# A change to a kernel

A Trainium2 kernel in raw Bass. Each change is traced through the code before it is run; then its result is given, and at the end why.

## The kernel

This version passes the check below. Parts that the changes do not touch are left out, as marked.

~~~python
from contextlib import ExitStack
import concourse.bass as bass
from concourse import mybir
F32 = mybir.dt.float32
BF16 = mybir.dt.bfloat16
I32 = mybir.dt.int32
ALU = mybir.AluOpType
ACT = mybir.ActivationFunctionType
AX_X = mybir.AxisListType.X
P = 128
T = 26
W = 112
R = 32
# ... lines 14 to 29 stand in the diff
    return CHUNKS[first][0], sum(CHUNKS[last])
def need(eng, sem, count):
    if not isinstance(count, int) or count > 0:
        eng.wait_ge(sem, count)
def opening(k):
    return isinstance(k, int) and k == 0
def repeat(eng, n, body):
# ... lines 37 to 40 left out
def phases(eng, iters, start, body):
    body(0, 0)
    for lo, hi, late in ((1, start, 0), (start, min(start + 1, iters), 1), (start + 1, iters, 2)):
        if lo < hi:
            with eng.Fori(lo, hi) as k:
                body(k, late)
class Marks:
    def __init__(self, sem, *names):
        self.sem, self.names = sem, names
    def of(self, ins):
        ins.then_inc(self.sem, 1)
# ... lines 52 to 63 stand in the diff
        for q in range(width):
            beside(k, late, q)
            for lag, stage in plan:
                if q >= lag:
                    stage(k, q - lag)
                elif not opening(k):
# ... lines 70 to 77 stand in the diff
                stage(iters - 1, width + q - lag)
def chunk(q):
    t0, nt = CHUNKS[q % NC_]
    return q // NC_, q % NC_, t0, nt
def gnn_kernel(nc, a, out):
    NPAD, C = a["x_rows"].shape
    N = a["nodes"]
    E = a["edges"]
    S = slabs_of(E)
    ITERS = S // U
    STEP = NODE_TILES * P
    STEPS = NPAD // STEP
    TILES = NPAD // P
    EPAD = S * T * P
    C1 = C + 1
    D = a["ea_nat"].shape[0]
    KW = a["w_hid0"].shape[0]
# ... lines 95 to 101 stand in the diff
    with ctx:
        def sb(name, shape, dt=F32, where=ctx):
            return where.enter_context(nc.sbuf_tensor(name, shape, dt))
        stage = [0]
        def pools(where, **banks):
            stage[0] += 1
            return {n: [where.enter_context(nc.psum_tensor(f"ps{stage[0]}_{n}{i}", [P, 512], F32)) for i in range(k)]
                    for n, k in banks.items()}
        class Sems(dict):
            def __init__(self, where, block):
                self.where, self.block = where, block
            def __missing__(self, n):
                self[n] = self.where.enter_context(nc.semaphore(f"{self.block}_{n}"))
                return self[n]
        sums = sb("sums", [C1, NPAD])
        rel = sb("rel", [P, S * T])
        head_i = sb("head_i", [1, HEADS], I32)
        base_i = sb("base_i", [1, S], I32)
        base_all = sb("base_all", [P, S])
        fits = sb("fits", [1, 1], I32)
        ident = sb("ident", [P, P])
        node_row = sb("node_row", [P, P])
        first = sb("first", [P, TILES])
# ... lines 125 to 129 left out
        w_hid1 = sb("w_hid1", [KE + 1, C + R], BF16)
        w_e0 = sb("w_e0", [C1, C])
# ... lines 132 to 152 left out
        q_rows = nc.dram_tensor("q_rows", (NPAD, C), F32, kind="Internal").ap()
        w_parts = nc.dram_tensor("w_parts", (4, EPAD), BF16, kind="Internal").ap()
        ea_parts = nc.dram_tensor("ea_parts", (3 * D + 1, EPAD), BF16, kind="Internal").ap()
        nf_rows = nc.dram_tensor("nf_rows", (NPAD, C), F32, kind="Internal").ap()
        w_hid0_rows = nc.dram_tensor("w_hid0_rows", (KW, C), BF16, kind="Internal").ap()
        near = nc.dram_tensor("near", (S, T * P), BF16, kind="Internal").ap()
        def chain(eng, sem):
            count = [0]
            def go(ins):
                count[0] += 1
                ins.then_inc(sem, 1)
                return count[0]
            def done():
                eng.wait_ge(sem, count[0])
# ... lines 167 to 174 left out
        with ExitStack() as st:
# ... lines 176 to 185 left out
            due = sb("due", [1, S], F32, st)
# ... lines 187 to 197 left out
            block = st.enter_context(nc.Block())
            @block.sync
            def _(sp):
# ... lines 201 to 212 left out
            def _(act):
                act.dma_start(w_parts[3:4, :], a["is_edge"]).then_inc(s["ones"], 16)
                act.dma_start(ea_parts[3 * D:3 * D + 1, :], a["is_edge"]).then_inc(s["ones"], 16)
                act.wait_ge(s["ones"], 32)
            @block.tensor
            def _(pe):
# ... lines 219 to 223 left out
            def _(v):
# ... lines 225 to 256 left out
                v.wait_ge(s["near"], 16)
# ... lines 258 to 262 left out
                v.tensor_copy(near_b[:], near_f[:]).then_inc(s["near"], 16)
# ... lines 264 to 276 left out
        def edge_pass(name, table, y=None, split_edges=False, stats=False, last=False):
            K = KE + 1 if last else KW
            HC = C + R if last else C
            M = C1 if last else C
            with ExitStack() as st:
# ... lines 282 to 288 stand in the diff
                part0 = [sb(f"{name}_part0_{i}", [P, CH * C1], BF16, st) for i in range(NC_)]
                part1 = [sb(f"{name}_part1_{i}", [P, CH * C1], BF16, st) for i in range(2)]
                part2 = [sb(f"{name}_part2_{i}", [P, CH * C1], BF16, st) for i in range(2)]
                hot = [sb(f"{name}_hot{i}", [P, CH * P], BF16, st) for i in range(2)]
# ... lines 293 to 299 stand in the diff
                    tot = sb("tot", [P, 2 * C], F32, st)
                    mom = sb("mom", [P, 2 * C], F32, st)
                    var = sb("var", [P, C], F32, st)
# ... lines 303 to 309 stand in the diff
                    xs = sb("xs", [P, NODE_TILES * C], F32, st)
                    xt = sb("xt", [C1, STEP], F32, st)
                    parts_y = sb("parts_y", [P, NODE_TILES * 6], F32, st)
                    mv_y = sb("mv_y", [P, NODE_TILES * 2], F32, st)
                    rstd = sb("rstd", [P, NODE_TILES], F32, st)
                    shift = sb("shift", [P, NODE_TILES], F32, st)
                    nf = sb("nf", [P, NODE_TILES * C], F32, st)
# ... lines 317 to 322 left out
                if split_edges:
# ... lines 324 to 331 left out
                    hid_p = [sb(f"hid_p{i}", [KE, C], BF16, st) for i in range(3)]
                    hid_t = sb("hid_t", [KE, C], F32, st)
                    tail_f = sb("tail_f", [KE + 1, R], F32, st)
                    hid_loads = [(hid_f[0], a["w_hid0"]), (hid_f[1], a["w_hid1"]), (pick[0], a["pick0"]),
                                 (pick[1], a["pick1"]), (tail_f, a["tail"])]
                ps = pools(st, hid=2, pre=2, win=2, **(dict(feat=1, node=1) if stats else dict(f=1, tot=1) if last else dict(node=1)))
                s = Sems(st, name)
# ... lines 339 to 370 stand in the diff
                    act.wait_ge(s["hid"], n + 1)
                    need(act, s["pre"], free)
                    act.activation(hid[b][0:C, 0:nt * P], ps["hid"][b][0:C, 0:nt * P], ACT.Relu).then_inc(s["rhid"], 1)
                def relu_features(act, q, b, n, free):
                    nt = CHUNKS[q % NC_][1]
                    act.wait_ge(s["f"], n + 1)
                    need(act, s["bn"], free)
                    act.activation(feat[b][:, 0:nt * P], ps["feat"][0][0:C, 0:nt * P], ACT.Relu).then_inc(s["rf"], 1)
                def tiles_of(x, nt, stride):
                    return x[:].rearrange("p (t c) -> p t c", c=stride)[:, 0:nt, 0:C]
                def relu_message(act, j, q, b, n, free, part_free):
                    t0, nt = CHUNKS[q % NC_]
                    m3 = got[j][:, t0 * C:(t0 + nt) * C].rearrange("p (t c) -> p t c", c=C)
                    act.wait_ge(s["add"], n + 1)
# ... lines 385 to 387 left out
                    act.activation(tiles_of(part0[q % NC_], nt, C1), m3, ACT.Relu).then_inc(s["part0"], 1)
                def subtract_first(v, q, b, n, free):
                    nt = CHUNKS[q % NC_][1]
                    v.wait_ge(s["part0"], n + 1)
# ... lines 392 to 394 left out
                def second_part(act, q, b, n, free):
# ... lines 396 to 398 left out
                    act.copy(tiles_of(part1[b], nt, C1), tiles_of(rem[b], nt, C)).then_inc(s["part1"], 1)
                def third_part(v, q, b, n, free):
                    nt = CHUNKS[q % NC_][1]
                    v.wait_ge(s["part1"], n + 1)
                    need(v, s["seg"], free)
                    v.tensor_tensor(tiles_of(part2[b], nt, C1), tiles_of(rem[b], nt, C), tiles_of(part1[b], nt, C1),
                                    ALU.subtract).then_inc(s["part2"], 1)
                def sum_window(pe, bank, hot_b, width, parts, t, start, stop):
                    for i, part in enumerate(parts):
                        mm = pe.matmul(bank[0:M, 0:width], part[:, t * C1:t * C1 + M], hot_b[:, t * width:(t + 1) * width],
                                       start=start and i == 0, stop=stop and i == 2)
                    return mm
# ... lines 411 to 415 left out
                def batch_statistics(v, slab, q, b, n):
# ... lines 417 to 421 left out
                    v.bn_stats(parts[:, c * 6:(c + 1) * 6], feat[b][:, 0:nt * P]).then_inc(s["bn"], 1)
                    if c == NC_ - 1:
# ... lines 424 to 426 left out
                        v.bn_aggr(mv1[:], parts[:]).then_inc(s["flush"], 1)
                        v.wait_ge(s["flush"], slab + 1)
                        v.tensor_copy(slab_mv[:, bass.ds(slab * 2, 2)], mv1[:]).then_inc(s["keep"], 1)
                def add_gathered(v, j, q, b, n, inc=True):
                    t0, nt = CHUNKS[q % NC_]
                    v.wait_ge(s["pre"], n + 1)
                    at = got[j][:, t0 * C:(t0 + nt) * C]
                    ins = v.tensor_tensor(at, at, ps["pre"][b][:, 0:nt * C], ALU.add)
                    return ins.then_inc(s["add"], 1) if inc else ins
                def add_squares(v, q, b, n):
# ... lines 437 to 439 left out
                    v.tensor_tensor(sumsq[:, 0:nt * C], sumsq[:, 0:nt * C], sq[b][:, 0:nt * C], ALU.add).then_inc(s["sumsq"], 1)
                def prepare(v):
# ... lines 442 to 451 left out
                        go(v.memset(none[:], -3e38))
                        go(v.memset(zeros[:], 0.0))
                        for x in acc:
                            go(v.memset(x[:], 0.0))
                        done()
# ... lines 457 to 464 stand in the diff
                        v.wait_ge(s["wf"], 16)
                        split(go, done, v, w_f[:], [x[:] for x in w_p])
                        go(v.memset(w_hid1[:], 0.0))
                        go(v.memset(sums[C:C1, :], 0.0))
                        v.wait_ge(s["hf"], 16 * len(hid_loads))
                        for x, m, to in ((hid_f[0], pick[0], w_hid0[:]), (hid_f[1], pick[1], w_hid1[0:KE, 0:C])):
                            K = x.shape[0]
# ... lines 472 to 483 left out
                    v.sem_inc(s["step"], 1)
# ... lines 485 to 504 left out
                def norm_nodes(v):
# ... lines 506 to 518 left out
                    v.wait_ge(s["root"], 1)
                    go(v.reciprocal(var[:], var[:]))
                    done()
                    go(v.tensor_tensor(node_g[:], var[:], gb_node[:, 0:C], ALU.mult))
                    done()
                    go(v.tensor_tensor(var[:], mom[:, 0:C], node_g[:], ALU.mult))
# ... lines 525 to 531 stand in the diff
                on_dve = Marks(s["n_dve"], *(("rows",) if split_edges else ("scaled", "added") if last else
                                             ("y", "stat0", "stat1", "aggr0", "aggr1", "recip", "shift", "x0", "x1",
                                              "nf0", "nf1", "acc0", "acc1")))
                def node_cols(i):
                    return bass.ds(i * STEP, STEP)
                def node_y(i):
                    return y[:, bass.ds(i * (NODE_TILES * C), NODE_TILES * C)]
# ... lines 539 to 541 left out
                def load_features(sp, i):
                    sp.wait_ge(s["step"], i + 1)
                    sp.nop(nofuse=True)
                    sp.dma_start(nf_in[:].rearrange("p (t c) -> p t c", c=C),
                                 nf_rows[node_cols(i), :].rearrange("(t p) c -> p t c", p=P)).then_inc(s["n_in"], 16)
                def first_layer(i):
                    nc.tensor.wait_ge(s["step"], i + 1)
# ... lines 549 to 553 left out
                def turn_cols(i):
                    on_act.wait(nc.tensor, "sums", i)
                    for t in range(NODE_TILES):
                        mm = nc.tensor.transpose(ps["node"][0][:, t * C:(t + 1) * C], cols[:, t * P:(t + 1) * P], ident[0:C, 0:C])
                    on_pe.of(mm)
                def second_rows(i):
                    on_act.wait(nc.tensor, "z", i)
                    for t in range(NODE_TILES):
                        mm = nc.tensor.matmul(ps["node"][0][:, t * C:(t + 1) * C], z[:, t * P:(t + 1) * P], w_conv[l][1][:],
                                              start=True, stop=True)
                    on_pe.of(mm)
                def turn_x2(i):
                    on_dve.wait(nc.tensor, "x1", i)
                    for t in range(NODE_TILES):
                        mm = nc.tensor.transpose(ps["node"][0][0:C, t * P:(t + 1) * P], xs[:, t * C:(t + 1) * C], ident[:])
                    on_pe.of(mm)
                def message_products(i):
                    on_act.wait(nc.tensor, "xt", i)
                    for t in range(NODE_TILES):
                        mm = nc.tensor.matmul(ps["node"][0][:, t * 2 * C:(t + 1) * 2 * C], xt[:, t * P:(t + 1) * P],
                                              w_wide[:, 0:2 * C], start=True, stop=True)
                    on_pe.of(mm)
                def node_products(i):
                    on_act.wait(nc.tensor, "pq", i)
                    for t in range(NODE_TILES):
                        mm = nc.tensor.matmul(ps["node"][0][:, t * C:(t + 1) * C], xt[:, t * P:(t + 1) * P],
                                              w_wide[:, 2 * C:3 * C], start=True, stop=True)
                    on_pe.of(mm)
                def relu_z(i):
                    on_pe.wait(nc.scalar, "a", i)
                    on_act.of(nc.scalar.activation(z[0:C, :], ps["node"][0][0:C, 0:STEP], ACT.Relu, bias=b_conv[l][0][:]))
                def clear_sums(i):
# ... lines 586 to 594 left out
                def root_y(i):
                    on_dve.wait(nc.scalar, "aggr1", i)
                    on_act.of(nc.scalar.activation(rstd[:], mv_y[:].rearrange("p (t m) -> p m t", m=2)[:, 1, :], ACT.Sqrt, bias=eps[:]))
                def copy_x2(i):
# ... lines 599 to 602 left out
                def store_pq(i):
# ... lines 604 to 610 left out
                def square_nf(i):
# ... lines 612 to 615 left out
                def copy_rows(i):
                    on_pe.wait(nc.vector, "turn", i)
                    on_dve.of(nc.vector.tensor_copy(rows_out[:], ps["node"][0][:, 0:NODE_TILES * C]))
                def residual(i):
# ... lines 620 to 631 left out
                def layer_norm(i):
# ... lines 633 to 642 left out
                def relu_nf(i):
# ... lines 644 to 648 left out
                def add_nf(i):
# ... lines 650 to 654 left out
                def end_step(i):
# ... lines 656 to 658 left out
                    v.sem_inc(s["step"], 1)
                def add_features(i):
                    v = nc.vector
                    v.wait_ge(s["n_in"], 16 * (i + 1))
                    at = nf_in[:].rearrange("p (t c) -> p t c", c=C)
                    on_dve.of(v.tensor_tensor(at, at, node_g[:].unsqueeze(1).to_broadcast([P, NODE_TILES, C]), ALU.mult))
                    on_dve.wait(v, "scaled", i)
                    on_dve.of(v.tensor_tensor(node_y(i), node_y(i), nf_in[:], ALU.add))
                    on_dve.wait(v, "added", i)
                    v.sem_inc(s["step"], 1)
                def node_stages(eng):
                    if last:
                        return [(3, add_features)] if eng is nc.vector else []
                    if split_edges:
                        return {nc.tensor: [(4, first_layer), (6, second_cols), (8, turn_cols)],
                                nc.scalar: [(5, relu_z), (7, relu_cols), (10, store_h1)],
                                nc.vector: [(9, copy_rows), (13, end_step)]}[eng]
                    return {nc.tensor: [(4, first_layer), (6, second_rows), (10, turn_x2), (12, message_products), (Q, node_products)],
                            nc.scalar: [(5, relu_z), (5, clear_sums), (8, root_y), (11, copy_x2), (13, store_pq), (Q + 2, square_nf)],
                            nc.vector: [(7, residual), (9, layer_norm), (Q + 1, relu_nf), (Q + 3, add_nf), (Q + 3, end_step)]}[eng]
                def node_steps(eng, lo, summed):
                    if eng is nc.sync:
                        if last:
                            if lo < STEPS:
                                with eng.Fori(lo, STEPS) as i:
                                    load_features(eng, i)
                        return
                    if eng is nc.gpsimd:
                        return
                    stages = node_stages(eng)
                    if eng is nc.tensor and not last:
                        for sem, count in summed:
                            eng.wait_ge(sem, count)
                        eng.nop(nofuse=True)
                    if stages and lo < STEPS:
                        with eng.Fori(lo, STEPS) as i:
# ... lines 695 to 720 stand in the diff
                        if split_edges:
                            load_piece(sp, k)
# ... lines 723 to 728 stand in the diff
                        if split_edges:
                            store_parts(sp, k)
                    phases(sp, ITERS, START, body)
                    if split_edges:
                        sp.wait_ge(s["init"], 1)
                        sp.dma_start(w_hid0_rows, w_hid0[:]).then_inc(s["whid"], 16)
                        sp.wait_ge(s["whid"], 16)
                        sp.wait_ge(s["eout"], 48 * ITERS)
                def load_piece(sp, k):
# ... lines 738 to 740 left out
                    sp.dma_start(e_f[:].rearrange("p (d i) -> p d i", d=D),
                                 a["ea_nat"][:, :, bass.ds(k * PIECE, PIECE)].rearrange("d p i -> p d i")).then_inc(s["ef"], 16)
# ... lines 743 to 761 left out
                def gpsimd_windows(gp):
                    def body(k):
                        for j in range(U):
                            for g, (_, end) in enumerate(GROUPS):
                                if not opening(k):
                                    gp.wait_ge(s["part0"], Q * (k - 1) + NC_ * j + end + 1)
                                if g == 0:
                                    gp.wait_ge(s[f"idx{j}"], 16 * (k + 1))
                                gp.nop(nofuse=True)
                                for t in range(*group_tiles(g)):
                                    gp.indirect_dma_start(got[j][:, t * C:(t + 1) * C], None, table,
                                                          bass.IndirectOffsetOnAxis(idx[j][:, t:t + 1], 0)
                                                          ).then_inc(s[f"got{j}{g}"], 16)
                    repeat(gp, ITERS, body)
# ... lines 776 to 788 stand in the diff
                        need(pe, s["add"], left(k, q))
# ... lines 790 to 813 stand in the diff
                    plan = [(0, lambda k, q: relu_hidden(act, q, q % 2, Q * k + q, left(k, q)))]
                    if stats:
                        plan += [(0, lambda k, q: relu_features(act, q, q % 2, Q * k + q, left(k, q)))]
                    def message(k, q):
                        part_free = Q * k + q - NC_ + 1
                        relu_message(act, chunk(q)[0], q, q % 2, Q * k + q, left(k, q), part_free)
# ... lines 820 to 824 left out
                def vector_windows(v):
                    def near_rows(k, q):
                        nt = chunk(q)[3]
                        v.wait_ge(s["hid"], Q * k + q + 1)
                        need(v, s["pre"], left(k, q))
                        v.tensor_scalar(hid[q % 2][C:C + R, 0:nt * P], ps["hid"][q % 2][C:C + R, 0:nt * P],
                                        0.0, None, ALU.is_equal).then_inc(s["hot_t"], 1)
                    def add_window(k, q):
                        j, c, _, _ = chunk(q)
# ... lines 834 to 843 stand in the diff
                        v.tensor_tensor(hot[q % 2][:, 0:nt * W].rearrange("p (t w) -> p t w", w=W),
                                        node_row[:, 0:W].unsqueeze(1).to_broadcast([P, nt, W]),
                                        rel[:, bass.ds((k * U + j) * T + t0, nt)].unsqueeze(2).to_broadcast([P, nt, W]),
                                        ALU.is_equal).then_inc(s["hot"], 1)
                    def add_rows(k, q):
                        j, c, _, _ = chunk(q)
                        for g, (start, _) in enumerate(GROUPS):
                            if c == start:
                                t0, t1 = group_tiles(g)
                                v.wait_ge(s[f"got{j}{g}"], 16 * (t1 - t0) * (k + 1))
                        add_gathered(v, j, q, q % 2, Q * k + q)
# ... lines 855 to 864 stand in the diff
                             (4, add_window), (2, one_hot)]
                    if stats:
                        plan += [(0, lambda k, q: batch_statistics(v, k * U + chunk(q)[0], q, q % 2, Q * k + q))]
                    plan += [(1, add_rows)]
                    if last:
                        plan += [(2, lambda k, q: add_squares(v, q, q % 2, Q * k + q))]
# ... lines 871 to 873 left out
                def sync_general(sp):
                    if split_edges:
# ... lines 876 to 883 left out
                        sp.wait_ge(s["eout"], 48 * ITERS)
                    def body(k):
                        if not opening(k):
                            sp.wait_ge(s["slab"], k)
# ... lines 888 to 891 left out
                def gpsimd_general(gp):
                    def body(k):
# ... lines 894 to 898 left out
                        for t in range(T):
                            gp.indirect_dma_start(got[0][:, t * C:(t + 1) * C], None, table,
                                                  bass.IndirectOffsetOnAxis(idx[0][:, t:t + 1], 0)).then_inc(s["got00"], 16)
                            if last:
                                gp.indirect_dma_start(got[1][:, t * C:(t + 1) * C], None, q_rows,
                                                      bass.IndirectOffsetOnAxis(q_idx[:, t:t + 1], 0)).then_inc(s["got10"], 16)
                    repeat(gp, S, body)
                def tensor_general(pe):
                    def body(k):
                        pe.wait_ge(s["row0"], ROWS * (k + 1))
                        if stats:
                            pe.wait_ge(s["srow0"], 48 * (k + 1))
                        for c, (t0, nt) in enumerate(CHUNKS):
# ... lines 912 to 917 left out
                            for t in range(nt):
                                mm = pe.matmul(ps["pre"][0][:, t * C:(t + 1) * C], hid[0][0:C if last else C1, t * P:(t + 1) * P],
                                               (w_e1 if last else w_e0)[:], start=True, stop=True)
                            mm.then_inc(s["pre"], 1)
                            pe.wait_ge(s["part2"], n + 1)
                            pe.nop(nofuse=True)
                            with pe.Fori(0, NW) as w:
                                pe.wait_ge(s["hot"], n * NW + w + 1)
                                for t in range(nt):
                                    mm = sum_window(pe, ps["win"][0], hot[0], P, (part0[c], part1[0], part2[0]), t,
                                                    t == 0, t == nt - 1)
                                mm.then_inc(s["win1"], 1)
# ... lines 930 to 943 left out
                def vector_general(v):
                    if split_edges:
                        repeat(v, ITERS, lambda k: split_piece(v, k))
                    def body(k):
                        need(v, s["slab"], k)
                        v.tensor_scalar(dst[:], rel[:, bass.ds(k * T, T)], base_all[:, bass.ds(k, 1)], None,
                                        ALU.add).then_inc(s["dst"], 1)
# ... lines 951 to 953 left out
                        for c, (t0, nt) in enumerate(CHUNKS):
                            n = k * NC_ + c
                            if last:
                                v.wait_ge(s["hid"], n + 1)
# ... lines 958 to 960 left out
                            if c == 0:
                                v.wait_ge(s["got00"], 16 * T * (k + 1))
                            if last:
                                if c == 0:
                                    v.wait_ge(s["got10"], 16 * T * (k + 1))
                                at = got[0][:, t0 * C:(t0 + nt) * C]
                                v.tensor_tensor(at, at, got[1][:, t0 * C:(t0 + nt) * C], ALU.add).then_inc(s["qadd"], 1)
                                v.wait_ge(s["qadd"], 2 * n + 1)
                                at3 = at.rearrange("p (t c) -> p t c", c=C)
                                v.tensor_tensor(at3, at3, c_all[:].unsqueeze(1).to_broadcast([P, nt, C]), ALU.add).then_inc(s["qadd"], 1)
# ... lines 971 to 974 left out
                            with v.Fori(0, NW) as w:
# ... lines 976 to 978 left out
                                v.tensor_tensor(hot[0][:, 0:nt * P].rearrange("p (t w) -> p t w", w=P),
                                                node_row[:].unsqueeze(1).to_broadcast([P, nt, P]),
                                                off[:, 0:nt].unsqueeze(2).to_broadcast([P, nt, P]),
                                                ALU.is_equal).then_inc(s["hot"], 1)
                                v.wait_ge(s["win1"], n * NW + w + 1)
                                at = sums[0:M, bass.ds(w * P, P)]
                                v.tensor_tensor(at, at, ps["win"][0][0:M, 0:P], ALU.add).then_inc(s["win0"], 1)
                                v.wait_ge(s["win0"], n * NW + w + 1)
                            if last:
                                add_squares(v, c, 0, n)
                        v.drain().then_inc(s["slab"], 1)
                    repeat(v, S, body)
                def both(eng, windows, general):
# ... lines 992 to 998 stand in the diff
                @block.sync
                def _(sp):
                    if split_edges:
                        sp.dma_start(w_f[:], a["w_nat"].rearrange("o p i -> (o p) i")).then_inc(s["wf"], 16)
                        for to, src in hid_loads:
                            sp.dma_start(to[:], src).then_inc(s["hf"], 16)
# ... lines 1005 to 1010 left out
                    if stats:
                        sp.wait_ge(s["step"], STEPS + 1)
                        sp.dma_start(p_rows[NPAD - 1:NPAD, :], none[:]).then_inc(s["pad"], 16)
                        sp.wait_ge(s["pad"], 16)
                @block.gpsimd
                def _(gp):
                    both(gp, gpsimd_windows, gpsimd_general)
                @block.tensor
                def _(pe):
# ... lines 1020 to 1031 left out
                def _(act):
# ... lines 1033 to 1044 left out
                def _(v):
                    prepare(v)
                    both(v, vector_windows, vector_general)
        def moments(v, ready, count, sem, k, y, parts, some, mv):
            n = UN * NODE_TILES
            v.wait_ge(ready, count)
            need(v, sem, (2 * n + 1) * k)
            for t in range(n):
                v.bn_stats(parts[:, t * 6:(t + 1) * 6], y[:, bass.ds((k * n + t) * C, C)]).then_inc(sem, 1)
            v.wait_ge(sem, (2 * n + 1) * k + n)
            v.nop(nofuse=True)
            for t in range(n):
                v.bn_aggr(some[:, 2 * t:2 * t + 2], parts[:, t * 6:(t + 1) * 6]).then_inc(sem, 1)
            v.wait_ge(sem, (2 * n + 1) * k + 2 * n)
            v.tensor_copy(mv[:, bass.ds(k * n * 2, n * 2)], some[:]).then_inc(sem, 1)
        def root(act, sem, mv, rstd):
            act.activation(rstd[:], mv[:].rearrange("p (t m) -> p m t", m=2)[:, 1, :], ACT.Sqrt, bias=eps[:]).then_inc(sem, 1)
        def scales(v, go, done, sem, mv, rstd, shift):
            v.wait_ge(sem, 1)
# ... lines 1064 to 1083 left out
        def finish(y, mv):
            with ExitStack() as st:
# ... lines 1086 to 1089 left out
                parts = sb("o_parts", [P, UN * NODE_TILES * 6], F32, st)
# ... lines 1091 to 1093 left out
                block = st.enter_context(nc.Block())
                n = UN * NODE_TILES
                iters = STEPS // UN
                @block.tensor
                def _(pe):
                    def add_up(k, q):
                        pe.wait_ge(s["sum"], UN * k + q + 1)
                        need(pe, s["y"], UN * k + q - 1)
                        for t in range(NODE_TILES):
                            mm = pe.matmul(ps["y"][q % 2][:, t * C:(t + 1) * C], part[q % 2][:, t * P:(t + 1) * P], w_fin[:],
                                           start=True, stop=True)
                        mm.then_inc(s["pe"], 1)
                    for i in range(CH):
                        mm = pe.matmul(ps["sq"][0][0:C, 0:1], sumsq[:, i * C:(i + 1) * C], ones[:, 0:1],
# ... lines 1108 to 1115 left out
                def _(act):
# ... lines 1117 to 1119 left out
                    def normalize(k):
                        for t in range(1, n, 2):
                            tile = k * n + t
                            at = y[:, bass.ds(tile * C, C)]
# ... lines 1124 to 1134 left out
                def _(v):
                    def add_products(k, q):
                        v.wait_ge(s["pe"], UN * k + q + 1)
                        at = y[:, bass.ds((k * UN + q) * NODE_TILES * C, NODE_TILES * C)]
# ... lines 1139 to 1141 left out
                    def normalize(k):
                        for t in range(0, n, 2):
                            tile = k * n + t
                            at = y[:, bass.ds(tile * C, C)]
                            v.tensor_scalar(at, at, rstd[:, bass.ds(tile, 1)], shift[:, bass.ds(tile, 1)],
                                            ALU.mult, ALU.add).then_inc(s["n0"], 1)
# ... lines 1148 to 1171 left out
                def _(sp):
                    def store(k):
# ... lines 1174 to 1176 left out
                        sp.dma_start(out[bass.ds(k * n * P, n * P), :].rearrange("(t p) c -> p t c", p=P),
                                     y[:, bass.ds(k * n * C, n * C)].rearrange("p (t c) -> p t c", c=C)).then_inc(s["out"], 16)
                    repeat(sp, iters, store)
                    sp.wait_ge(s["out"], 16 * iters)
# ... lines 1181 to 1185 left out
def kernel(x, src, dst, edge_attr_4, edge_weight1, **w):
# ... lines 1187 to 1189 left out
    N, C = x.shape
    E = src.shape[0]
    S = slabs_of(E)
    EPAD = S * T * P
    NPAD = -(-N // (UN * NODE_TILES * P)) * UN * NODE_TILES * P
# ... lines 1195 to 1198 left out
    def row(v):
        return np.asarray(v).reshape(1, -1)
    def col(v):
        return np.asarray(v).reshape(-1, 1)
    def parts_of(W, b):
        return np.tile(np.concatenate([W, W, W, b]), (3, 1))
    D = edge_attr_4.shape[1]
    rows = padded(x, NPAD, 0)
# ... lines 1207 to 1214 stand in the diff
    W_msg = np.asarray(w["L1_gnn_W_msg"])
    zero = np.zeros((1, C), f32)
    arrays = {
        "x_rows": rows,
        "x_tiles": rows.reshape(-1, P, C).transpose(1, 0, 2).reshape(P, -1),
        "x_cols": rows.T,
# ... lines 1221 to 1230 left out
        "node_row": np.tile(np.arange(P, dtype=f32), (P, 1)),
        "is_node": (np.arange(NPAD) < N).astype(f32).reshape(-1, P).T,
        "first": np.tile(np.arange(0, NPAD, P, dtype=f32), (P, 1)),
# ... lines 1234 to 1258 left out
~~~

## The check

Each version is built for the chip and then run in the instruction-level simulator with its race detector on. The run must end, and the outputs must be finite and agree with the reference within bounds. A version can fail by a data race, a semaphore race, a deadlock, NaN or inf, wrong values, a read of memory that it has not written, or a refusal by the build. The simulator fills memory that was never written with NaN and refuses most reads of bytes that still belong to an earlier tile. The race detector takes semaphore waits and drains, with what follows from them, as order. Queue order serves between TensorE's matmuls and transposes, except in the row-tile case below; on another engine it does not order a compute instruction's write after an earlier compute instruction's read, whatever the distance. It also counts as data races, when nothing orders them, two engines on one PSUM bank and 32-partition quadrant, reads included; two matmuls from different row tiles of one tiling mode into one bank and quadrant; and two Pool instructions in which different Q7 cores both read or both write the same 16 partitions, the cores being counted from each operand's start partition. A wait on an engine's compute instruction covers its earlier compute instructions. Most reads of SBUF or PSUM bytes last written under another tensor's name are refused, padding included.

## Change 1, to the kernel above

~~~diff
--- before.py
+++ after.py
@@ -14,16 +14,19 @@
 CH = 4
 CHUNKS = [(t, min(CH, T - t)) for t in range(0, T, CH)]
 NC_ = len(CHUNKS)
-U = 2
+U = 4
+HALF = 2
 Q = U * NC_
+QH = HALF * NC_
 NODE_TILES = 2
 UN = 10
 EPS = 1e-5
 def slabs_of(edges):
     return -(-edges // (T * P * U)) * U
 def inner_steps(n, npad, slabs):
-    iters, step = slabs // U, NODE_TILES * P
-    return max(min((n * (iters - 1) // iters - P) // step, npad // step, iters - 1), 0)
+    halves, step = slabs // HALF, NODE_TILES * P
+    steps = min((n * (halves - 1) // halves - P) // step, npad // step, halves - 1)
+    return max(steps // (U // HALF) * (U // HALF), 0)
 GROUPS = [(0, (NC_ + 1) // 2 - 1), ((NC_ + 1) // 2, NC_ - 1)]
 def group_tiles(g):
     first, last = GROUPS[g]
@@ -52,12 +55,15 @@
     def wait(self, eng, name, i):
         eng.wait_ge(self.sem, len(self.names) * i + self.names.index(name) + 1)
 def staged(eng, iters, width, plan, ahead=None, start=None, side=()):
+    parts = U // HALF
+    half = width // parts
     def beside(k, late, q):
+        h, at = q // half, q % half
         for place, stage in side:
-            if late > 0 and place == q:
-                stage(k - start)
-            if late > 1 and place == q + width:
-                stage(k - start - 1)
+            if late > 0 and place == at:
+                stage((k - start) * parts + h)
+            if (late > 1 or (late and h)) and place == at + half:
+                stage((k - start) * parts + h - 1)
     def body(k, late):
         if ahead:
             ahead(k)
@@ -70,8 +76,8 @@
                     stage(k - 1, q - lag + width)
     phases(eng, iters, iters if start is None else start, body)
     for place, stage in side:
-        if place >= width and start < iters:
-            stage(iters - 1 - start)
+        if place >= half and start < iters:
+            stage((iters - start) * parts - 1)
     for q in range(max(lag for lag, _ in plan)):
         for lag, stage in plan:
             if q < lag:
@@ -95,7 +101,8 @@
     KE = a["w_hid1"].shape[0]
     HEADS = S * NC_
     COLS = EPAD // P
-    FIRST = ITERS - inner_steps(N, NPAD, S)
+    PAIRS = U // HALF
+    FIRST = ITERS - inner_steps(N, NPAD, S) // PAIRS
     PIECE = COLS // ITERS
     assert STEPS % UN == 0 and COLS % ITERS == 0 and S <= P and N < NPAD and C + R <= P
     ctx = ExitStack()
@@ -282,7 +289,7 @@
                 idx = [sb(f"{name}_idx{j}", [P, T], I32, st) for j in range(U)]
                 got = [sb(f"{name}_got{j}", [P, T * C], F32, st) for j in range(U)]
                 AT = 64 if stats else 0
-                row = [sb(f"{name}_row{j}", [AT + K, T * P], BF16, st) for j in range(U)]
+                row = [sb(f"{name}_row{r}", [AT + K, T * P], BF16, st) for r in range(HALF)]
                 hid = [sb(f"{name}_hid{i}", [P, CH * P], F32, st) for i in range(2)]
                 msg = [sb(f"{name}_msg{i}", [P, CH * C], F32, st) for i in range(2)]
                 rem = [sb(f"{name}_rem{i}", [P, CH * C], F32, st) for i in range(2)]
@@ -293,7 +300,7 @@
                 dst = sb(f"{name}_dst", [P, T], F32, st)
                 off = sb(f"{name}_off", [P, CH], F32, st)
                 if last:
-                    w_q = [sb(f"{name}_w_q{j}", [P, NC_ * C], F32, st) for j in range(U)]
+                    w_q = [sb(f"{name}_w_q{r}", [P, NC_ * C], F32, st) for r in range(HALF)]
                     sq = [sb(f"{name}_sq{i}", [P, CH * C], F32, st) for i in range(2)]
                     spread = sb("spread", [C, P], F32, st)
                     slab_sq = sb("slab_sq", [C, S], F32, st)
@@ -303,7 +310,7 @@
                     nf_in = sb("nf_in", [P, NODE_TILES * C], F32, st)
                     q_idx = sb(f"{name}_q_idx", [P, T], I32, st)
                 if stats:
-                    srow = [row[j][0:KE, :] for j in range(U)]
+                    srow = [row[r][0:KE, :] for r in range(HALF)]
                     feat = [sb(f"{name}_feat{i}", [C, CH * P], F32, st) for i in range(2)]
                     parts = sb(f"{name}_parts", [C, NC_ * 6], F32, st)
                     mv1 = sb(f"{name}_mv1", [C, 2], F32, st)
@@ -339,32 +346,34 @@
                 block = st.enter_context(nc.Block())
                 def left(k, q):
                     return Q * k + q - 1
-                def load_rows(sp, j, slab):
+                def turn(k, j):
+                    return PAIRS * k + j // HALF
+                def load_rows(sp, r, slab):
                     src, n = (ea_parts, 3 * D + 1) if last else (w_parts, 4)
                     at = bass.ds(slab * (T * P), T * P)
                     for i in range(3):
-                        sp.dma_start(row[j][AT + i * n:AT + (i + 1) * n, :], src[:, at]).then_inc(s[f"row{j}"], 16)
+                        sp.dma_start(row[r][AT + i * n:AT + (i + 1) * n, :], src[:, at]).then_inc(s[f"row{r}"], 16)
                     if last:
-                        sp.dma_start(row[j][KE:KE + 1, :], near[bass.ds(slab, 1), :]).then_inc(s[f"row{j}"], 16)
+                        sp.dma_start(row[r][KE:KE + 1, :], near[bass.ds(slab, 1), :]).then_inc(s[f"row{r}"], 16)
                     if stats:
                         for i in range(3):
                             n = 3 * D + 1
-                            sp.dma_start(srow[j][i * n:(i + 1) * n, :], ea_parts[:, at]).then_inc(s[f"srow{j}"], 16)
+                            sp.dma_start(srow[r][i * n:(i + 1) * n, :], ea_parts[:, at]).then_inc(s[f"srow{r}"], 16)
                 ROWS = 16 * (4 if last else 3)
                 def load_idx(sp, j, slab):
                     sp.dma_start(idx[j][:], a["src_t"][bass.ds(slab, 1)].rearrange("s p t -> (s p) t")).then_inc(s[f"idx{j}"], 16)
                 w_hid = w_hid1 if last else w_hid0_at if stats else w_hid0
-                def hidden(pe, j, q, b, n, free):
+                def hidden(pe, r, q, b, n, free):
                     t0, nt = CHUNKS[q % NC_]
                     need(pe, s["rhid"], free)
                     if last:
                         need(pe, s["hot_t"], free)
-                    pe.matmul(ps["hid"][b][0:HC, 0:nt * P], w_hid[:], row[j][AT:AT + K, t0 * P:(t0 + nt) * P],
+                    pe.matmul(ps["hid"][b][0:HC, 0:nt * P], w_hid[:], row[r][AT:AT + K, t0 * P:(t0 + nt) * P],
                               start=True, stop=True).then_inc(s["hid"], 1)
-                def features(pe, j, q, b, n, free):
+                def features(pe, r, q, b, n, free):
                     t0, nt = CHUNKS[q % NC_]
                     need(pe, s["rf"], n)
-                    pe.matmul(ps["feat"][0][0:C, 0:nt * P], w_hid1[0:KE, 0:C], srow[j][:, t0 * P:(t0 + nt) * P],
+                    pe.matmul(ps["feat"][0][0:C, 0:nt * P], w_hid1[0:KE, 0:C], srow[r][:, t0 * P:(t0 + nt) * P],
                               start=True, stop=True).then_inc(s["f"], 1)
                 def relu_hidden(act, q, b, n, free):
                     nt = CHUNKS[q % NC_][1]
@@ -457,8 +466,8 @@
                     if last:
                         fold_edges(v)
                         norm_nodes(v)
-                        for j in range(U):
-                            v.tensor_copy(w_q[j][0:C, :].rearrange("p (k c) -> p k c", c=C),
+                        for r in range(HALF):
+                            v.tensor_copy(w_q[r][0:C, :].rearrange("p (k c) -> p k c", c=C),
                                           w_e1[:].unsqueeze(1).to_broadcast([C, NC_, C]))
                     if split_edges:
                         go, done = chain(v, s["wcut"])
@@ -525,7 +534,7 @@
                     done()
                     go(v.tensor_tensor(node_b[:], gb_node[:, C:2 * C], var[:], ALU.subtract))
                     done()
-                START = max(1, ITERS - STEPS) if last else FIRST
+                START = max(1, ITERS - STEPS // PAIRS) if last else FIRST
                 l = 1 if stats else 0
                 on_pe = Marks(s["n_pe"], *(("a", "b", "turn") if split_edges else ("a", "b", "turn", "pq", "nf")))
                 on_act = Marks(s["n_act"], *(("z", "cols", "sums") if split_edges else ("z", "clear", "root", "y", "xt", "pq", "sq")))
@@ -695,26 +704,29 @@
                             for _, stage in stages:
                                 stage(i)
                 def sync_windows(sp):
-                    def free(sem, k, j, c):
-                        if not opening(k):
-                            sp.wait_ge(s[sem], Q * (k - 1) + NC_ * j + c + 1)
+                    def free(sem, k, j):
+                        if not opening(k) or j >= HALF:
+                            sp.wait_ge(s[sem], Q * k + NC_ * (j - HALF + 1))
                             sp.nop(nofuse=True)
                     def slab_idx(k, j):
-                        free("add", k, j, GROUPS[-1][0])
+                        if not opening(k):
+                            for g in range(len(GROUPS)):
+                                t0, t1 = group_tiles(g)
+                                sp.wait_ge(s[f"got{j}{g}"], 16 * (t1 - t0) * k)
+                            sp.nop(nofuse=True)
                         load_idx(sp, j, k * U + j)
                     def slab_rows(k, j):
-                        free("hid", k, j, NC_ - 1)
+                        r = j % HALF
+                        free("hid", k, j)
                         if stats:
-                            free("f", k, j, NC_ - 1)
-                        load_rows(sp, j, k * U + j)
+                            free("f", k, j)
+                        load_rows(sp, r, k * U + j)
                         if last:
-                            free("pre", k, j, NC_ - 1)
+                            free("pre", k, j)
                             for c in range(NC_):
                                 h = sp.value_load(head_i[0:1, bass.ds((k * U + j) * NC_ + c, 1)], min_val=0, max_val=N - R)
-                                sp.dma_start(w_q[j][C:C + R, c * C:(c + 1) * C], q_rows[bass.ds(h, R), :]).then_inc(s[f"q{j}"], 16)
+                                sp.dma_start(w_q[r][C:C + R, c * C:(c + 1) * C], q_rows[bass.ds(h, R), :]).then_inc(s[f"q{r}"], 16)
                     def body(k, late):
-                        if late and last:
-                            load_features(sp, k - START)
                         if opening(k):
                             for j in range(U):
                                 slab_idx(k, j)
@@ -723,6 +735,8 @@
                             if opening(k):
                                 sp.wait_ge(s["wout"], 48)
                         for j in range(U):
+                            if late and last and j % HALF == 0:
+                                load_features(sp, (k - START) * PAIRS + j // HALF)
                             if not opening(k):
                                 slab_idx(k, j)
                             slab_rows(k, j)
@@ -776,13 +790,14 @@
                 def tensor_windows(pe):
                     def hidden_rows(k, q):
                         j, c, _, _ = chunk(q)
+                        r = j % HALF
                         if c == 0:
-                            pe.wait_ge(s[f"row{j}"], ROWS * (k + 1))
-                        hidden(pe, j, q, q % 2, Q * k + q, left(k, q))
+                            pe.wait_ge(s[f"row{r}"], ROWS * (turn(k, j) + 1))
+                        hidden(pe, r, q, q % 2, Q * k + q, left(k, q))
                         if stats:
                             if c == 0:
-                                pe.wait_ge(s[f"srow{j}"], 48 * (k + 1))
-                            features(pe, j, q, q % 2, Q * k + q, left(k, q))
+                                pe.wait_ge(s[f"srow{r}"], 48 * (turn(k, j) + 1))
+                            features(pe, r, q, q % 2, Q * k + q, left(k, q))
                     def pre(k, q):
                         j, c, t0, nt = chunk(q)
                         pe.wait_ge(s["rhid"], Q * k + q + 1)
@@ -790,24 +805,25 @@
                         if last:
                             pe.wait_ge(s["hot_t"], Q * k + q + 1)
                             if c == 0:
-                                pe.wait_ge(s[f"qc{j}"], k + 1)
+                                pe.wait_ge(s[f"qc{j % HALF}"], turn(k, j) + 1)
                         for t in range(nt):
                             mm = pe.matmul(ps["pre"][q % 2][:, t * C:(t + 1) * C], hid[q % 2][0:P if last else C1, t * P:(t + 1) * P],
-                                           w_q[j][:, c * C:(c + 1) * C] if last else w_e0[:], start=True, stop=True)
+                                           w_q[j % HALF][:, c * C:(c + 1) * C] if last else w_e0[:], start=True, stop=True)
                         mm.then_inc(s["pre"], 1)
                     def segment(k, q):
                         j, c, t0, nt = chunk(q)
+                        r = j % HALF
                         if c == 0:
-                            need(pe, s[f"win{j}"], k)
+                            need(pe, s[f"win{r}"], turn(k, j))
                         pe.wait_ge(s["part2"], Q * k + q + 1)
                         pe.wait_ge(s["hot"], Q * k + q + 1)
                         for t in range(nt):
-                            mm = sum_window(pe, ps["win"][j], hot[q % 2], W, (part0[q % NC_], part1[q % 2], part2[q % 2]), t,
+                            mm = sum_window(pe, ps["win"][r], hot[q % 2], W, (part0[q % NC_], part1[q % 2], part2[q % 2]), t,
                                             t0 + t == 0, t0 + t == T - 1)
                         mm.then_inc(s["seg"], 1)
                     def summed(i):
-                        for j in range(U):
-                            pe.wait_ge(s[f"win{j}"], i + START)
+                        for r in range(HALF):
+                            pe.wait_ge(s[f"win{r}"], i + START * PAIRS)
                     staged(pe, ITERS, Q, [(0, hidden_rows), (1, pre), (3, segment)],
                            start=START, side=([] if last else [(4, summed)]) + node_stages(pe))
                 def scalar_windows(act):
@@ -834,10 +850,11 @@
                         if c < NC_ - 1:
                             return
                         b = v.value_load(base_i[0:1, bass.ds(k * U + j, 1)], min_val=0, max_val=N - W)
+                        r = j % HALF
                         v.wait_ge(s["seg"], Q * k + q + 1)
-                        need(v, s[f"win{1 - j}"], k + j)
+                        need(v, s[f"win{1 - r}"], turn(k, j) + r)
                         at = sums[0:M, bass.ds(b, W)]
-                        v.tensor_tensor(at, at, ps["win"][j][0:M, 0:W], ALU.add).then_inc(s[f"win{j}"], 1)
+                        v.tensor_tensor(at, at, ps["win"][r][0:M, 0:W], ALU.add).then_inc(s[f"win{r}"], 1)
                     def one_hot(k, q):
                         j, _, t0, nt = chunk(q)
                         need(v, s["seg"], left(k, q))
@@ -855,10 +872,11 @@
                     def add_constants(k, q):
                         j, c, _, _ = chunk(q)
                         if c == 0:
-                            v.wait_ge(s[f"q{j}"], 16 * NC_ * (k + 1))
-                            at = w_q[j][C:C + R, :].rearrange("p (k c) -> p k c", c=C)
+                            r = j % HALF
+                            v.wait_ge(s[f"q{r}"], 16 * NC_ * (turn(k, j) + 1))
+                            at = w_q[r][C:C + R, :].rearrange("p (k c) -> p k c", c=C)
                             v.tensor_tensor(at, at, c_all[C:C + R, :].unsqueeze(1).to_broadcast([R, NC_, C]),
-                                            ALU.add).then_inc(s[f"qc{j}"], 1)
+                                            ALU.add).then_inc(s[f"qc{r}"], 1)
                     plan = [(0, near_rows), (0, add_constants)] if last else []
                     plan += [(2, lambda k, q: subtract_first(v, q, q % 2, Q * k + q, left(k, q))),
                              (3, lambda k, q: third_part(v, q, q % 2, Q * k + q, left(k, q))),
@@ -992,7 +1010,7 @@
                     flag = eng.value_load(fits[:], min_val=0, max_val=1)
                     with eng.If(flag == 1):
                         windows(eng)
-                        node_steps(eng, ITERS - START, [(s[f"win{j}"], ITERS) for j in range(U)])
+                        node_steps(eng, (ITERS - START) * PAIRS, [(s[f"win{r}"], ITERS * PAIRS) for r in range(HALF)])
                     with eng.Else():
                         general(eng)
                         node_steps(eng, 0, [(s["slab"], S)])
@@ -1207,8 +1225,8 @@
     src_p = padded(src, EPAD, NPAD - 1).reshape(S, T, P)
     dst_p = padded(dst, EPAD, -1).reshape(S, T, P)
     heads = dst_p[:, ::CH, 0]
-    first_iter = S // U - inner_steps(N, NPAD, S)
-    due = ((np.arange(S) // U - first_iter + 1) * NODE_TILES * P).astype(f32).reshape(1, -1)
+    first_half = S // HALF - inner_steps(N, NPAD, S)
+    due = ((np.arange(S) // HALF - first_half + 1) * NODE_TILES * P).astype(f32).reshape(1, -1)
     tail = np.zeros((3 * (3 * D + 1) + 1, R), f32)
     tail[3 * D] = -np.arange(R)
     tail[-1] = 1
~~~

### Trace

**Step 1. The diff, hunk by hunk.**
- Constants: `U` 2→4, `HALF`=2, `QH`=14 (new). With T=26 and CH=4, NC_=7, so `Q` goes 14→28. `inner_steps` counts halves and rounds down to a multiple of 2.
- `staged`: `parts`=2, `half`=14; side stages run once per half; tail indices change.
- `PAIRS`=2; `FIRST` is in iterations.
- `row`, `w_q`, `srow`: two buffers, indexed by r. `idx` and `got` grow to four.
- `turn`, `load_rows`, `hidden`, `features`: index r, semaphores `row{r}` and `srow{r}`.
- `prepare`: `w_q` copy loop over HALF.
- `START` for `last`.
- `sync_windows`: new waits for `idx`, `row` and `w_q`; `load_features` moves into the j loop.
- `tensor_windows`: `row{r}`, `qc`, `win{r}` counts, banks `ps["win"][r]`.
- `add_window`, `add_constants`: r and turn.
- `node_steps` call: start and counts times PAIRS.
- Host: `first_half` and `due` per half.

**Step 2. `row` buffers.** Can slab j overwrite row[r] while slab j-2 is still read? `sp.wait_ge(s[sem], Q * k + NC_ * (j - HALF + 1))` gives, for k=0: j=2 waits for 7, j=3 for 14. For k=1: j=0 waits for 21, j=1 for 28, j=2 for 35. Slab 2 of k=0 ends at chunk 20, so the count is 21, which matches k=1, j=0. The reader waits for `ROWS * (turn(k, j) + 1)`: k=0, j=2 gives 2·ROWS, k=1, j=0 gives 3·ROWS. The next load starts only after the previous one was waited for and consumed, so loads do not mix in one count. The `hid`/`f`/`pre` waits cover all matmuls that read row, srow and w_q.

**Step 3. `idx` buffers.** The old `add` wait is gone. The new one is `got{j}{g}` ≥ 16·(t1-t0)·k: 256k for group 0 (tiles 0 to 15) and 160k for group 1 (tiles 16 to 25). That is the full completion of every gather reading idx[j] in trip k-1. Gathers of trip k come after `idx{j}` ≥ 16(k+1), so they cannot fill the count early. The four `got` tensors keep their `part0` wait: Q·(k-1)+7j+end+1, right with Q=28.

**Step 4. Does the sync queue stall?** In trip 0, j=2 waits for hid 7, which needs slab 0's loads and the preloaded idx. In trip k, `slab_idx(k, 3)` comes after hid ≥ 28k+7, needing slab 4k only. `load_piece` stands before these waits. `store_parts` follows hid ≥ 28k+14. The vector side of the split is partly left out; nothing printed makes those 14 chunks depend on the store of the same trip.

**Step 5. Window sums.** `need(v, s[f"win{1 - r}"], turn(k, j) + r)`: k=0 j=0 is 0 and skipped; j=1 needs win0 ≥ 1; j=2 needs win1 ≥ 1; j=3 needs win0 ≥ 2; k=1 j=0 needs win1 ≥ 2. Each is the preceding slab. `segment` needs win{r} ≥ turn before reusing its bank: j=2 waits for 1. This closes.

**Step 6. Node thresholds.** `summed(i)` waits for i+2·START, meaning all halves before the current one. On the host, half h has due (h-first_half+1)·256, and first_half = 2·ITERS-inner = 2·FIRST because inner is even. A window still open at step i therefore begins at or past (i+1)·256. FIRST is at least 1, since inner ≤ 2·ITERS-2.

**Step 7. Side stages at their places.** The loop now does `h, at = q // half, q % half`, so at is 0..13. A stage fires where `place == at` (places 0..13) or `place == at + half` (places 14..27). Which places does `node_stages` use? The `split_edges` pass uses 4 to 13: all fire. The `last` pass uses 3: fires. The stats pass lists `(Q, node_products)`, `(Q + 2, square_nf)`, `(Q + 1, relu_nf)`, `(Q + 3, add_nf)`, `(Q + 3, end_step)`. No hunk alters those lines, and printed code uses `QH` nowhere. With Q=28 the places are 28, 29, 30 and 31.

**Step 8. Is there another place where they fire?** The old test `place == q + width` reached 14..27 with Q=14, so Q+3=17 matched at q=3 of the next trip. Now 28..31 exceed 27, so none matches in any trip or half. The closing loop `if place >= half and start < iters` calls each once, with index `(iters - start) * parts - 1`, only after all trips have ended on that engine.

**Step 9. Consequence by numbers, stats pass, k=START.** `prepare` raises `step` to 1. In half 0, i=0, `first_layer(0)` waits for step ≥ 1 and runs at q=4. The other stages with places up to 13 run in half 0. The second half begins at q=14. At q=18, at=4, h=1: `summed(1)`, then `first_layer(1)` with `nc.tensor.wait_ge(s["step"], i + 1)`, needing 2. The only windowed increment of `step` in this pass is `end_step`, whose place 31 is never met inside the loop. TensorE stops at q=18.

**Step 10. Can VectorE still reach its tail and raise `step`?** It needs all chunks of all trips: `add_rows` waits for `pre`, raised by TensorE at q=19 and later. TensorE is stopped, so `pre` stays short. VectorE blocks within a few chunks and never reaches the tail. ScalarE also blocks at `relu_z(1)` on mark "a" of i=1. The cycle is closed: TensorE awaits `step`, VectorE awaits `pre`.

**Step 11. Is the loop surely entered?** It is when inner_steps is above 0; being even, it is then at least 2, so i=1 exists. It is zero only for a tiny graph or very few slabs. The values of N and E are left out. The `fits` flag must be 1 for the windowed branch; the general branch runs stages in plain order with no places and would not hang. The passing version's lookahead design suggests inputs that take the windowed branch.

**Step 12. Space.** Two more `got` of 26·C·4 bytes and a doubled PIECE are the growth; N and C are not printed, so no total can be formed.

**Step 13. Weighing.** Buffers, counts and thresholds agree. The stats pass leaves five side stages at places past the end of the new two-half range, so `step` never reaches 2. This stall does not depend on timing, and the earlier pass has no fault seen. The forecast is a deadlock in the second edge pass; it would be avoided only if no inner steps exist or the general branch is taken.

Verdict before the run: it deadlocks (chance of passing: 5 in 100).

### Result

The version deadlocked.

~~~text
DeadlockException: Deadlock detected!
simulate(): machine quiescent with 15 timeline(s) still parked — deadlock:
  Core 0: PE waits for DVE, DVE waits for ACT, ACT waits for PE.
  The program has branches, so an instruction said to be still to come may never run.
  Core 0: PE is stuck at I-12183 (Matmult, kernel.py:558): conv1_step (Sem181) is 1 and must be >= 2. DVE I-18674 (EventSemaphore, just before kernel.py:402) would add 1, but comes 457 instructions after I-17628, where DVE is stuck; 2 more instructions would add to it.
  Core 0: DVE is stuck at I-17628 (BNStats, kernel.py:431): conv1_rf (Sem186) is 242 and must be >= 243. ACT I-14772 (Activation, kernel.py:387) adds 1 on each pass of its loop, and ACT is stuck in that loop at I-15035; 69 more instructions would add to it.
  Core 0: ACT is stuck at I-15035 (EventSemaphore, just before kernel.py:382): conv1_hid (Sem168) is 242 and must be >= 243. PE I-11752 (Matmult, kernel.py:371) adds 1 on each pass of its loop, and PE is stuck in that loop a
~~~

## Trying a fix

Steps 7 to 10 found this fault: the PE's wait for `conv1_step` ≥ 2 is `first_layer(1)`, because `end_step` stays at place `Q + 3` = 31. Counts 242 and 243 give 28·8 + 18, the q = 18 of step 9. The message is cut after ACT's line.

~~~diff
--- before.py
+++ after.py
@@ -683,7 +683,7 @@
                                 nc.scalar: [(5, relu_z), (7, relu_cols), (10, store_h1)],
                                 nc.vector: [(9, copy_rows), (13, end_step)]}[eng]
-                    return {nc.tensor: [(4, first_layer), (6, second_rows), (10, turn_x2), (12, message_products), (Q, node_products)],
-                            nc.scalar: [(5, relu_z), (5, clear_sums), (8, root_y), (11, copy_x2), (13, store_pq), (Q + 2, square_nf)],
-                            nc.vector: [(7, residual), (9, layer_norm), (Q + 1, relu_nf), (Q + 3, add_nf), (Q + 3, end_step)]}[eng]
+                    return {nc.tensor: [(4, first_layer), (6, second_rows), (10, turn_x2), (12, message_products), (QH, node_products)],
+                            nc.scalar: [(5, relu_z), (5, clear_sums), (8, root_y), (11, copy_x2), (13, store_pq), (QH + 2, square_nf)],
+                            nc.vector: [(7, residual), (9, layer_norm), (QH + 1, relu_nf), (QH + 3, add_nf), (QH + 3, end_step)]}[eng]
                 def node_steps(eng, lo, summed):
                     if eng is nc.sync:
~~~

With `QH` = 14 the five stages fire at places 0 to 3 of the next half, with index i. `end_step(i)` then raises `step` to i + 2 before `first_layer(i + 1)` at place 4, and the order of the marks is kept. No buffer grows. The last pass, which the deadlock hid, remains a risk: its `nf_in` and `w_q` waits have not been reached, though their counts agree. A pass is likely. Chance of passing: 90 in 100.

The patched version stopped with an error in the simulator.

~~~text
RuntimeError: Attempt to wait on semaphore #109 finish_f_in but uncleared and last updated by setup_dve
~~~

### A second try, on top of the first

The deadlock is gone, and a fault that it hid shows: `finish` waits on `f_in`, semaphore #109, whose last update came under the name `setup_dve`. A number has been handed out again without a clear. In the first message conv1 already stood at 168 to 186, and the core has 256, so the numbers likely ran out and wrapped in `finish`. Raising `U` from 2 to 4 set this off: `idx{j}` grows from 2 names to 4 and `got{j}{g}` from 4 to 8, 6 more per edge pass, likely 18 over three; `row`, `q`, `qc` and `win` kept 2. Left-out lines hold the clearing rules. A repair has to return to the old number of names while keeping four buffers, so slabs j and j + 2 share, each transfer group waiting for the earlier one's full count.

~~~diff
--- before.py
+++ after.py
@@ -362,5 +362,5 @@
                 ROWS = 16 * (4 if last else 3)
                 def load_idx(sp, j, slab):
-                    sp.dma_start(idx[j][:], a["src_t"][bass.ds(slab, 1)].rearrange("s p t -> (s p) t")).then_inc(s[f"idx{j}"], 16)
+                    sp.dma_start(idx[j][:], a["src_t"][bass.ds(slab, 1)].rearrange("s p t -> (s p) t")).then_inc(s[f"idx{j % HALF}"], 16)
                 w_hid = w_hid1 if last else w_hid0_at if stats else w_hid0
                 def hidden(pe, r, q, b, n, free):
@@ -710,9 +710,11 @@
                             sp.nop(nofuse=True)
                     def slab_idx(k, j):
+                        r = j % HALF
+                        need(sp, s[f"idx{r}"], 16 * turn(k, j))
                         if not opening(k):
                             for g in range(len(GROUPS)):
                                 t0, t1 = group_tiles(g)
-                                sp.wait_ge(s[f"got{j}{g}"], 16 * (t1 - t0) * k)
-                            sp.nop(nofuse=True)
+                                sp.wait_ge(s[f"got{r}{g}"], 16 * (t1 - t0) * (turn(k, j) - 1))
+                        sp.nop(nofuse=True)
                         load_idx(sp, j, k * U + j)
                     def slab_rows(k, j):
@@ -780,11 +782,14 @@
                                 if not opening(k):
                                     gp.wait_ge(s["part0"], Q * (k - 1) + NC_ * j + end + 1)
+                                r = j % HALF
+                                t0, t1 = group_tiles(g)
                                 if g == 0:
-                                    gp.wait_ge(s[f"idx{j}"], 16 * (k + 1))
+                                    gp.wait_ge(s[f"idx{r}"], 16 * (turn(k, j) + 1))
+                                need(gp, s[f"got{r}{g}"], 16 * (t1 - t0) * turn(k, j))
                                 gp.nop(nofuse=True)
-                                for t in range(*group_tiles(g)):
+                                for t in range(t0, t1):
                                     gp.indirect_dma_start(got[j][:, t * C:(t + 1) * C], None, table,
                                                           bass.IndirectOffsetOnAxis(idx[j][:, t:t + 1], 0)
-                                                          ).then_inc(s[f"got{j}{g}"], 16)
+                                                          ).then_inc(s[f"got{r}{g}"], 16)
                     repeat(gp, ITERS, body)
                 def tensor_windows(pe):
@@ -868,5 +873,5 @@
                             if c == start:
                                 t0, t1 = group_tiles(g)
-                                v.wait_ge(s[f"got{j}{g}"], 16 * (t1 - t0) * (k + 1))
+                                v.wait_ge(s[f"got{j % HALF}{g}"], 16 * (t1 - t0) * (turn(k, j) + 1))
                         add_gathered(v, j, q, q % 2, Q * k + q)
                     def add_constants(k, q):
~~~

The six extra names per pass are gone, so the count should equal that of the passing kernel. Every increment on a shared semaphore follows full completion of the earlier turn, so no wait can be filled early. The `idx` reload needs gathers up to turn − 2, hence count turn − 1. The new waits look only at older transfers and close no cycle. The left-out allocation rules remain the risk; a pass is likely. Chance of passing: 86 in 100.

The patched version passed the check.

The runs confirm the place repair and that six fewer names per pass suffice. The patched version, not run on a chip, cures both faults. Its price is overlap: the gathers of one group in slabs j and j + 2 can no longer be in flight together. "Left-out lines hold the clearing rules" was a guess, as were the wrap and its 18 names; the printed `Sems` takes numbers and nothing printed clears them. "A repair has to return to the old number of names" is too strong: a clear before a number serves again would also meet the rule. The patch keeps the number of names down and leaves the handling of reused numbers as it was.

## Why change 1 failed

Two rules decide the case.

A stage place is safe only inside the range that `beside` can match, here 0 to 27, and the stage that raises `step` has to be reachable without any work that stands after the wait for its next value. Before the change `Q` was 14 and the test was `place == q + width`, so place 17 fired at q=3 of the next trip, before place 4.

A semaphore number that still holds a count may not serve a new name until it is back at 0, as a clear would put it. Otherwise the new name starts at the old count, and a wait for at least a count can be met before its own increments. With two `idx` and four `got` names per pass the kernel passed; with the extra names it did not.

By the code's own waits a chip would hang on the first fault too (not run): no other increment can come first, and the Trainium skill's page on debugging hangs lists unsatisfiable semaphore waits as a cause.

The trace in hindsight. The forecast of a deadlock was right; steps 7 to 9 decided it, down to q=18. No step counted semaphore names, so the second fault, in `finish`, went unforeseen. The first try's "A pass is likely" missed it as well.

Step 10 misplaces the other two parked engines. "VectorE awaits `pre`" is false: `batch_statistics` precedes `add_rows` in the plan and waits for `rf` 243. "ScalarE also blocks at `relu_z(1)`" is false: that is place 5, q=19, and ACT stops earlier, at `relu_hidden` of q=18. "raised by TensorE at q=19 and later" is also off: the next `pre`, for chunk 17, comes at q=18 after `beside`.

Step 12's growth omits two more `idx` of 26·4 = 104 bytes per partition.

Step 11 left the branch open; the result settles it: the windowed branch ran, with START=8.

To carry over. When a change splits a software-pipelined trip into parts, recompute every stage place written in terms of the old width and test each against the range the dispatcher can match, starting with the stage that raises the semaphore the next step waits for. When it multiplies buffers, count the semaphore names that grow with them over the whole kernel, and check that a number is cleared before it serves again.
